# A change to a kernel

A Trainium2 kernel in raw Bass. Each change is traced through the code before it is run; then its result is given, and at the end why.

## The inputs

From the reference program:

~~~python
kernel_name = 'mk_rec_standalone_d1_rec_r8_69d5db'
_drawn_inputs = setup_inputs
def setup_inputs(seed: int=0):
    np.random.seed(seed)
    _w = jnp.asarray
    def _rec_inputs():
        import jax
        import jax.numpy as jnp
        _rk = jax.random.key(seed)
        r_target_item = -9.80646e-05 + 1.00041 * jax.random.normal(jax.random.fold_in(_rk, 1), (2048, 64), jnp.float32)
        r_history_sequence = -9.97791e-05 + 0.999858 * jax.random.normal(jax.random.fold_in(_rk, 2), (2048, 200, 64), jnp.float32)
        r_mask = jax.random.randint(jax.random.fold_in(_rk, 3), (2048, 1, 200), 0, 2, jnp.int32)
        return (r_target_item, r_history_sequence, r_mask)
    r_target_item, r_history_sequence, r_mask = _rec_inputs()
    def _L0_rec_setup():
        import jax, jax.numpy as jnp
        import numpy as np
        INPUT_DIM = 64
        ATTN_DIM = 128
        SCALE = ATTN_DIM ** 0.5
        key = jax.random.key(seed)
        k1, k2, k3, k4, k5, k6, k7 = jax.random.split(key, 7)
        B, L = (1024, 200)
        target_item = jax.random.normal(k1, (B, INPUT_DIM), dtype=jnp.float32)
        history_sequence = jax.random.normal(k2, (B, L, INPUT_DIM), dtype=jnp.float32)
        mask = jax.random.randint(k3, (B, 1, L), 0, 2, dtype=jnp.int32)
        s = 1.0 / np.sqrt(INPUT_DIM)
        W_q = jax.random.normal(k4, (INPUT_DIM, ATTN_DIM), dtype=jnp.float32) * s
        W_k = jax.random.normal(k5, (INPUT_DIM, ATTN_DIM), dtype=jnp.float32) * s
        W_v = jax.random.normal(k6, (INPUT_DIM, ATTN_DIM), dtype=jnp.float32) * s
        W_o = jax.random.normal(k7, (ATTN_DIM, INPUT_DIM), dtype=jnp.float32) * (1.0 / np.sqrt(ATTN_DIM))
        return {'target_item': target_item, 'history_sequence': history_sequence, 'mask': mask, 'W_q': W_q, 'W_k': W_k, 'W_v': W_v, 'W_o': W_o}
    _L0_rec_all = _L0_rec_setup()
    _L0_rec_in = {k: v for k, v in _L0_rec_all.items() if k in ('W_q', 'W_k', 'W_v', 'W_o')}
    del _L0_rec_all
    return {'r_target_item': r_target_item, 'r_history_sequence': r_history_sequence, 'r_mask': r_mask, 'L0_rec_W_q': _L0_rec_in['W_q'], 'L0_rec_W_k': _L0_rec_in['W_k'], 'L0_rec_W_v': _L0_rec_in['W_v'], 'L0_rec_W_o': _L0_rec_in['W_o']}
def setup_inputs(seed=0):
    import zlib
    import numpy as np
    out = dict(_drawn_inputs(seed))
    spreads = {}
    factors = {}
    for name, (base, spread) in spreads.items():
        noise = np.random.default_rng([zlib.crc32(name.encode()), seed]).standard_normal(out[name].shape)
        drawn = base * np.exp(spread * noise) if base else spread * noise
        out[name] = jnp.asarray(drawn.astype(out[name].dtype))
    for name, factor in factors.items():
        out[name] = (out[name] * factor).astype(out[name].dtype)
    return out
~~~

## The kernel

This version passes the check below. Lines that stand in the diff are not repeated here, as marked.

~~~python
from contextlib import ExitStack
import concourse.bass as bass
from concourse import mybir
F32 = mybir.dt.float32
I32 = mybir.dt.int32
ALU = mybir.AluOpType
ACT = mybir.ActivationFunctionType
AX_X = mybir.AxisListType.X
P = 128
B, L, D, A = 2048, 200, 64, 128
SCALE = float(A) ** 0.5
BLOCKS = B // P
DIRECT = BLOCKS // 4
WINDOWS = BLOCKS - DIRECT
TILES, STEPS, PAIRS, PAR = 4, 4, 4, 2
TP = STEPS * PAIRS
L0, L1, LR = 128, 64, 8
COLS = P // TILES
CHUNKS = WINDOWS * STEPS
# ... lines 20 to 32 stand in the diff
        def bank(name):
            return ctx.enter_context(nc.psum_tensor(name, [P, 512], F32))
        def sem(name):
            return ctx.enter_context(nc.semaphore(name))
        hist = sb("hist", [P, STEPS, TILES, 2, 2 * L])
        h0 = sb("h0", [P, STEPS, TILES, PAIRS * P])
        h1 = sb("h1", [P, TILES, STEPS, 2 * P])
        hr = sb("hr", [P, TILES, P])
        rest = sb("rest", [P, TILES, TP, LR])
        g_all = sb("g_all", [P, WINDOWS * P])
        g_cols = sb("g_cols", [P, TILES, STEPS, 2, COLS])
        tgt = sb("tgt", [P, BLOCKS, D])
        tgt_t = sb("tgt_t", [D, B])
        msk = sb("msk", [P, L], I32)
        const = sb("const", [P, C_END])
        w0 = sb("w0", [P, TILES, STEPS, COLS])
        w1 = sb("w1", [P, 2, TILES, COLS])
        wr = sb("wr", [P, TILES, COLS])
        msk_own = sb("msk_own", [P, 2 * L])
        masked = sb("masked", [P, 2 * L])
        att = sb("att", [P, 3 * P])
        picked = sb("picked", [P, 18, D])
        csum = sb("csum", [P, P])
        csum_t = sb("csum_t", [D, P])
        dhist = sb("dhist", [P, STEPS, CHUNK, D])
        dmask = sb("dmask", [P, WINDOWS, STEPS * CHUNK], I32)
        dg = sb("dg", [P, WINDOWS + 1, D])
        dg_now = sb("dg_now", [P, 2, D])
        by_g = sb("by_g", [P, 2, CHUNK, D])
        by_a = sb("by_a", [P, 2, CHUNK, D])
        dscore = sb("dscore", [P, CHUNK])
        dmasked = sb("dmasked", [P, CHUNK])
        datt = sb("datt", [P, 2, CHUNK])
# ... lines 66 to 74 stand in the diff
        ba = [bank("ba0"), bank("ba1")]
        bd = [bank("bd0"), bank("bd1")]
        ps_at = ps_misc[:, 0:3 * P]
# ... lines 78 to 84 stand in the diff
        g_placed = sem("g_placed")
        rest_copied = sem("rest_copied")
        scored = sem("scored")
        msk_placed, masked_done, att_ready = sem("msk_placed"), sem("masked_done"), sem("att_ready")
        at_done = sem("at_done")
        weights_placed = sem("weights_placed")
        ctx_done, ctx_read = sem("ctx_done"), sem("ctx_read")
        csum_ready = sem("csum_ready")
        dloaded = [sem(f"direct_loaded{s}") for s in range(STEPS)]
# ... lines 94 to 103 stand in the diff
        block = ctx.enter_context(nc.Block())
        @block.sync
        def _(sp):
            def value(x):
                return x if isinstance(x, int) else sp.snap(x)
            def load(block, s, half):
                sp.dma_start(hist[:, s, 2 * half:2 * half + 2].rearrange("p t q l -> p (t q l)"),
                             history[bass.ds(block, 1), half].rearrange("o p n -> (o p) n")).then_inc(loaded[s][half], 16)
            def load_direct(block, s):
                sp.dma_start(dhist[:, s].rearrange("p l d -> p (l d)"),
                             direct[bass.ds(block, 1)].rearrange("o p n -> (o p) n")).then_inc(dloaded[s], 16)
            def load_mask(row):
                sp.dma_start(msk[:], mask[bass.ds(row, P), :]).then_inc(msk_loaded, 16)
            def store(w, row):
                sp.dma_start(out[bass.ds(row, P), :], tgt[:, bass.ds(w, 1), :].rearrange("p o d -> p (o d)")).then_inc(out_stored, 16)
            def window(w):
                last = w - 1
                for s in range(STEPS):
                    if s == STEPS - 1:
                        row, placed = value(w * P), value(w)
                        sp.wait_ge(msk_placed, placed)
                        load_mask(row)
                    block = value(w * STEPS + s)
                    filled = value(last * ACT_N + index(ACT_FILLS, "F4", s) + 1)
                    sp.wait_ge(act_filled, filled)
                    load(block, s, 0)
# ... lines 130 to 151 stand in the diff
                w2, row = value(w - 2), value((w - 2) * P)
# ... lines 153 to 166 stand in the diff
            nc.gpsimd.memset(g_cols[:], 0.0).then_inc(zeroed, 1)
            nc.gpsimd.memset(w0[:], 0.0).then_inc(zeroed, 1)
            def times_g(w, s):
                n, b = w * STEPS + s, s % 2
                pool.wait_ge(dloaded[s], (w + 1) * 16)
                ge(pool, dscored, n - 1)
                pool.wait_ge(dg_set, w * 2 + b + 1)
                nc.gpsimd.tensor_tensor(by_g[:, b], dhist[:, s], dg_now[:, b].rearrange("p (o d) -> p o d", o=1).broadcast_to([P, CHUNK, D]),
                                        ALU.mult).then_inc(by_g_done, 1)
            def times_a(w, s):
                n, b = w * STEPS + s, s % 2
                pool.wait_ge(datt_done, n + 1)
# ... lines 179 to 185 stand in the diff
                    times_a(0, s - 1)
            with pool.Fori(1, WINDOWS) as w:
                for s in range(STEPS):
                    times_g(w, s)
                    if s > 0:
                        times_a(w, s - 1)
                    else:
                        times_a(w - 1, STEPS - 1)
            times_a(WINDOWS - 1, STEPS - 1)
        @block.scalar
        def _(act):
            def place_g(w):
                for par in range(PAR):
                    rows = slice(par * D, (par + 1) * D)
                    if isinstance(w, int):
                        src = g_all[rows, w * P:(w + 1) * P]
                    else:
                        src = g_all[rows, bass.ds(w * P, P)]
                    src = src.rearrange("p (t u i r) -> p t u i r", t=TILES, u=STEPS * 2, i=2)[:, :, :, :, par]
                    flat = g_cols[rows].rearrange("p t s q c -> p t (s q c)")
                    dst = bass.AP(flat.tensor, flat.offset + par,
                                  [flat.ap[0], [STEPS * 2 * COLS, TILES], [COLS + 4, STEPS * 2], [2, 2]])
                    last = nc.scalar.copy(dst, src)
                last.then_inc(g_placed, 1)
            def place_mask(w):
                act.wait_ge(msk_loaded, (w + 1) * 16)
                ge(act, masked_done, w)
                at = 0
                for cut, n in CUTS:
                    for i in range(2):
                        last = nc.scalar.activation(msk_own[:, cut + i * n:cut + (i + 1) * n], msk[:, at:at + n], ACT.Copy,
                                                    scale=const[:, C_SELS + i:C_SELS + i + 1])
                    at += n
                last.then_inc(msk_placed, 1)
            def copy_rest(w, s):
                for half in range(2):
                    act.wait_ge(loaded[s][half], (w + 1) * 16)
                if s == 0:
                    ge(act, act_filled, w * ACT_N)
                nc.scalar.copy(rest[:, :, s * PAIRS:(s + 1) * PAIRS, :].rearrange("p t (q i) l -> p t q (i l)", i=2),
                               hist[:, s, :, :, 2 * (L0 + L1):2 * L]).then_inc(rest_copied, 1)
            def window(w, more):
                k = 0
                for name, s, b in ACT_FILLS:
                    if name == "F0" and s == STEPS - 1 and more:
                        act.wait_ge(scored, w + 1)
                        place_g(w + 1)
                    if name == "F1":
                        copy_rest(w, s)
                    if name == "F3" and s == 0:
                        place_mask(w)
                    k += 1
                    act.wait_ge(act_filled, w * ACT_N + k)
                    if name == "F4":
                        dst = h1[:, 0:2, s, :]
                        src = ba[b][:].rearrange("p (t n) -> p t n", t=2)
                    elif name == "FR":
                        dst, src = hr[:].rearrange("p t n -> p (t n)"), ba[b][:]
                    else:
                        dst = h0[:, s, int(name[1]), :]
# ... lines 246 to 287 stand in the diff
                nc.vector.tensor_reduce(dscore[:], by_g[:, b], AX_X, ALU.add).then_inc(dscored, 1)
                dve.wait_ge(dscored, n + 1)
                m = dmask[:, w, s * CHUNK:(s + 1) * CHUNK] if isinstance(w, int) else \
                    dmask[:, bass.ds(w, 1), s * CHUNK:(s + 1) * CHUNK].rearrange("p o l -> p (o l)")
                nc.vector.tensor_tensor(dmasked[:], dscore[:], m, ALU.mult).then_inc(dmasked_done, 1)
                dve.wait_ge(dmasked_done, n + 1)
                ge(dve, by_a_done, n - 1)
                nc.vector.tensor_scalar(datt[:, b], dmasked[:], 0.0, None, ALU.max).then_inc(datt_done, 1)
            def add_up(w, s):
                n, b = w * STEPS + s, s % 2
# ... lines 298 to 311 stand in the diff
                    i = index(fills, name, s)
                    b = fills[i][2]
                    dve.wait_ge(dve_filled, base + i + 1)
                    if name == "F5":
                        op = nc.vector.tensor_copy(h1[:, 2:4, s, :], bd[b][:].rearrange("p (t n) -> p t n", t=2))
                    elif name == "CT":
# ... lines 318 to 329 stand in the diff
                dve.wait_ge(msk_placed, w + 1)
                nc.vector.tensor_tensor(masked[:], ps_score[:, 0:2 * L], msk_own[:], ALU.mult).then_inc(masked_done, 1)
                dve.wait_ge(masked_done, w + 1)
                for k, (cut, n) in enumerate(CUTS):
                    a, b = (masked[:, cut + i * n:cut + (i + 1) * n].rearrange("p (o l) -> p o l", o=1).broadcast_to([P, P // n, n])
                            for i in range(2))
                    op = nc.vector.tensor_tensor(att[:, k * P:(k + 1) * P].rearrange("p (o l) -> p o l", l=n), a, b, ALU.add)
# ... lines 337 to 343 stand in the diff
                nc.vector.tensor_scalar(dst, ps_at[:, 0:P].rearrange("p (t s k) -> p t s k", t=TILES, s=STEPS),
                                        0.0, None, ALU.max)
                for sp_ in range(2):
                    nc.vector.scalar_tensor_tensor(
                        out=w1[:, sp_], in0=ps_at[:, P:2 * P].rearrange("p (t c) -> p t c", t=TILES), scalar=0.0,
                        in1=const[:, C_SEL1 + sp_ * COLS:C_SEL1 + (sp_ + 1) * COLS].rearrange("p (o c) -> p o c", o=1).broadcast_to([P, TILES, COLS]),
                        op0=ALU.max, op1=ALU.mult)
                nc.vector.scalar_tensor_tensor(
# ... lines 352 to 361 stand in the diff
                    r = nc.vector.tensor_tensor(picked[:, at:at + n, :], ps.rearrange("p (k d) -> p k d", d=D),
                                                const[:, c:c + n].rearrange("p (k o) -> p k o", o=1).broadcast_to([P, n, D]),
                                                ALU.mult)
                    r.then_inc(ctx_read, 1)
                dve.wait_ge(ctx_read, w * 3)
                nc.vector.tensor_reduce(csum[:, 0:D], picked[:].rearrange("p k d -> p d k"), AX_X, ALU.add).then_inc(csum_ready, 1)
            def finish(w, filled):
# ... lines 369 to 374 stand in the diff
                op = nc.vector.tensor_tensor(t, bd[1][:, 0:D], t, ALU.add)
                op.then_inc(dve_emptied, 1)
            nc.vector.memset(csum[:], 0.0).then_inc(csum_ready, 1)
            window(0, False)
# ... lines 379 to 431 stand in the diff
                        pe.wait_ge(loaded[s][half], (w + 1) * 16)
                if s == 0 and q == 0:
                    pe.wait_ge(g_placed, w + 1)
                    ge(pe, masked_done, w)
                for t in range(TILES):
                    r = nc.tensor.matmul(ps_score[t * COLS:(t + 1) * COLS, 0:2 * L], g_cols[:, t, s, q, :],
                                         hist[:, s, t, q, :],
                                         start=(s == 0 and q == 0), stop=(s == STEPS - 1 and q == 1),
                                         tile_position=(0, t * COLS))
                if s == STEPS - 1 and q == 1:
                    r.then_inc(scored, 1)
            def sum0(w, s):
                pe.wait_ge(act_emptied, (w - 1) * ACT_N + index(ACT_FILLS, "F3", s) + 1)
                for t in range(TILES):
                    nc.tensor.matmul(ps_c0[t * COLS:(t + 1) * COLS, :], w0[:, t, s, :], h0[:, s, t, :],
                                     start=(s == 0), stop=(s == STEPS - 1), tile_position=(0, t * COLS))
            def sum1(w, j):
                pe.wait_ge(act_emptied, (w - 1) * ACT_N + index(ACT_FILLS, "F4", 2 * j + 1) + 1)
                pe.wait_ge(dve_emptied, (w - 1) * DVE_N + index(DVE_FILLS, "F5", 2 * j + 1) + 1)
                for t in range(TILES):
                    nc.tensor.matmul(ps_c1[t * COLS:(t + 1) * COLS, :], w1[:, j, t, :],
                                     h1[:, t, 2 * j:2 * j + 2, :].rearrange("p s n -> p (s n)"),
                                     start=(j == 0), stop=(j == 1), tile_position=(0, t * COLS))
            def sum_rest(w):
                pe.wait_ge(act_emptied, w * ACT_N)
                for t in range(TILES):
                    r = nc.tensor.matmul(ps_cr[t * COLS:(t + 1) * COLS, :], wr[:, t, :], hr[:, t, :],
                                         start=True, stop=True, tile_position=(0, t * COLS))
                r.then_inc(ctx_done, 1)
            def before_sums(w):
                pe.wait_ge(weights_placed, w)
                ge(pe, ctx_read, (w - 1) * 3)
            def free(w, fills, n, emptied, banks, name, s):
                i = index(fills, name, s)
                b = fills[i][2]
                last = max(k for k in range(-n, i) if fills[k % n][2] == b)
                ge(pe, emptied, w * n + last + 1)
                return banks[b]
            def act_bank(w, name, s):
                return free(w, ACT_FILLS, ACT_N, act_emptied, ba, name, s)
            def dve_bank(w, name, s):
                return free(w, DVE_FILLS, DVE_N, dve_emptied, bd, name, s)
            def turn0(w, s, t):
                ps = act_bank(w, f"F{t}", s)
                for r in range(PAIRS):
                    op = nc.tensor.transpose(ps[:, r * P:(r + 1) * P], hist[:, s, t, r // 2, r % 2 * L0:(r % 2 + 1) * L0], ident)
                op.then_inc(act_filled, 1)
            def turn1(w, s, half):
                if not half:
                    pe.wait_ge(rest_copied, w * STEPS + s + 1)
                ps = dve_bank(w, "F5", s) if half else act_bank(w, "F4", s)
                for k in range(4):
                    t, c = 2 * half + k // 2, k % 2
                    op = nc.tensor.transpose(ps[:, k * P:(k + 1) * P], hist[:, s, t, c, 2 * L0:2 * (L0 + L1)], ident)
                op.then_inc(dve_filled if half else act_filled, 1)
            def turn_rest(w):
                pe.wait_ge(rest_copied, (w + 1) * STEPS)
                ps = act_bank(w, "FR", STEPS - 1)
                for t in range(TILES):
                    op = nc.tensor.transpose(ps[:, t * P:(t + 1) * P], rest[:, t, :, :].rearrange("p r l -> p (r l)"), ident)
                op.then_inc(act_filled, 1)
            def turn_weights(w):
                pe.wait_ge(att_ready, w + 1)
                ge(pe, ctx_read, w * 3)
                for k in range(len(CUTS)):
                    op = nc.tensor.transpose(ps_at[:, k * P:(k + 1) * P], att[:, k * P:(k + 1) * P], ident)
                op.then_inc(at_done, 1)
            def csum_turn(w, b):
                pe.wait_ge(csum_ready, w + 1)
                nc.tensor.transpose(b[:, 0:P], csum[:], ident).then_inc(dve_filled, 1)
            def out_product(b, emptied):
                pe.wait_ge(dve_emptied, emptied)
                nc.tensor.matmul(b[:, 0:D], csum_t[:], m_out[:], start=True, stop=True).then_inc(dve_filled, 1)
            def window(w, sums, more):
                for s in range(STEPS):
                    last = s == STEPS - 1
                    ahead = (lambda q: score(w, s + 1, q)) if not last else (lambda q: score(w + 1, 0, q))
                    if sums:
                        if s == 0:
                            before_sums(w)
                            sum0(w, 0)
                        elif s == 1:
                            sum0(w, 1)
                            sum0(w, 2)
                        elif s == 2:
                            sum1(w, 1)
                            sum_rest(w)
                    turn0(w, s, 0)
                    turn0(w, s, 1)
                    if sums:
                        if s == 0:
                            sum1(w, 0)
                        elif s == 1:
                            sum0(w, 3)
                    if last:
                        csum_turn(w, dve_bank(w, "CT", s))
                    turn1(w, s, 0)
                    turn0(w, s, 2)
                    if last:
                        turn_weights(w)
                    if more or not last:
                        ahead(0)
                    turn0(w, s, 3)
                    turn1(w, s, 1)
                    if last:
                        out_product(dve_bank(w, "OUT", s), w * DVE_N + index(DVE_FILLS, "CT", s) + 1)
# ... lines 538 to 546 stand in the diff
            window(WINDOWS - 1, True, False)
            w = WINDOWS
            before_sums(w)
            for s in range(STEPS):
                sum0(w, s)
# ... lines 552 to 568 stand in the diff
    p = np.arange(P)
    c[:, C_ID:C_ID + P] = np.eye(P)
    b = p % COLS
    s, pr, par = b // 8, b // 2 % PAIRS, b % 2
    c[p, C_SELS + pr % 2] = 1
    c[p, C_SELC + pr * 2 + par] = 1
    c[p, C_SELD + (s % 2) * 4 + (pr // 2) * 2 + par] = 1
    c[p, C_SELE + par] = 1
    col = np.arange(COLS)
    for j in range(2):
        c[:, C_SEL1 + j * COLS:C_SEL1 + (j + 1) * COLS] = (col // 16 == j) & (col // 2 % 2 == (p // L1)[:, None])
    c[:, C_SELR:C_SELR + COLS] = col // 2 == (p // LR)[:, None]
    return c
def kernel(**inputs):
    import numpy as np
    import concourse.bacc as bacc
    from concourse.bass_utils import run_bass_kernel_spmd
    nc = bacc.Bacc("TRN2", target_bir_lowering=False, num_devices=1)
    history = np.asarray(inputs["r_history_sequence"])
    hist = history[:WINDOWS * P].reshape(WINDOWS, TILES, STEPS, 2, 2, PAR, L, D)
    hist = hist.transpose(0, 2, 5, 7, 1, 3, 4, 6)
    laid, at = [], 0
    for _, n in CUTS:
        laid.append(hist[..., at:at + n].reshape(WINDOWS * STEPS, P, TILES, 2, 2 * n))
        at += n
    hist = np.concatenate(laid, axis=-1).reshape(WINDOWS * STEPS, P, 2, TILES * 2 * L)
    hist = np.ascontiguousarray(hist.transpose(0, 2, 1, 3))
    direct = np.zeros((DIRECT, P, BLOCK_CHUNKS * CHUNK, D), history.dtype)
    direct[:, :, :L] = history[WINDOWS * P:].reshape(DIRECT, P, L, D)
    direct = direct.reshape(DIRECT, P, BLOCK_CHUNKS, CHUNK * D).transpose(0, 2, 1, 3)
    mask = np.asarray(inputs["r_mask"]).reshape(B, L)
# ... lines 600 to 615 stand in the diff
    out = nc.dram_tensor("out", (B, D), F32, kind="ExternalOutput").ap()
    attention_kernel(nc, *args, out)
    r = run_bass_kernel_spmd(nc, [arrays], core_ids=[0])
    return r.results[0]["out"]
~~~

## The check

Each version is built for the chip and then run in the instruction-level simulator with its race detector on. The run must end, and the outputs must be finite and agree with the reference within bounds. A version can fail by a data race, a semaphore race, a deadlock, NaN or inf, wrong values, a read of memory that it has not written, or a refusal by the build. The simulator fills memory that was never written with NaN and refuses most reads of bytes that still belong to an earlier tile. The race detector takes semaphore waits and drains, with what follows from them, as order. Queue order serves between TensorE's matmuls and transposes, except in the row-tile case below; on another engine it does not order a compute instruction's write after an earlier compute instruction's read, whatever the distance. It also counts as data races, when nothing orders them, two engines on one PSUM bank and 32-partition quadrant, reads included; two matmuls from different row tiles of one tiling mode into one bank and quadrant; and two Pool instructions in which different Q7 cores both read or both write the same 16 partitions, the cores being counted from each operand's start partition. A wait on an engine's compute instruction covers its earlier compute instructions. Most reads of SBUF or PSUM bytes last written under another tensor's name are refused, padding included.

## Change 1, to the kernel above

~~~diff
--- before.py
+++ after.py
@@ -20,13 +20,15 @@
 CHUNK = -(-L * DIRECT // CHUNKS)
 BLOCK_CHUNKS = CHUNKS // DIRECT
 assert CHUNK * BLOCK_CHUNKS >= L
+LOAD_BEHIND = 2
+WEIGH_BEHIND = 2
 CUTS = ((0, L0), (2 * L0, L1), (2 * (L0 + L1), LR))
 C_ID, C_SELS, C_SELC, C_SELD, C_SELE, C_SEL1, C_SELR, C_END = 0, 128, 130, 138, 146, 148, 212, 244
 ACT_ORDER = [(f"F{f}", s) for s in range(STEPS) for f in (0, 1, 4, 2, 3)] + [("FR", STEPS - 1)]
 ACT_FILLS = [(name, s, k % 2) for k, (name, s) in enumerate(ACT_ORDER)]
 DVE_FILLS = [("F5", 0, 0), ("F5", 1, 1), ("F5", 2, 0), ("CT", 3, 1), ("F5", 3, 0), ("OUT", 3, 1)]
 ACT_N, DVE_N = len(ACT_FILLS), len(DVE_FILLS)
-def attention_kernel(nc, target, history, direct, mask, direct_mask, wq, wk, wv, wo, consts, out):
+def attention_kernel(nc, target, target_t, history, direct, mask, direct_mask, weights, consts, out):
     with ExitStack() as ctx:
         def sb(name, shape, dt=F32):
             return ctx.enter_context(nc.sbuf_tensor(name, shape, dt))
@@ -66,9 +68,8 @@
         parts = sb("parts", [P, WINDOWS, STEPS, D])
         dsum = sb("dsum", [P, DIRECT, D])
         dsum_t = sb("dsum_t", [D, DIRECT, P])
-        wq_s, wk_s, wv_s = sb("wq_s", [D, A]), sb("wk_s", [D, A]), sb("wv_s", [D, A])
-        wo_s = sb("wo_s", [A, D])
-        w_t = sb("w_t", [A, 3, D])
+        w_s = sb("w_s", [A, 4, D])
+        warm = sb("warm", [P, 1])
         m_score = sb("m_score", [D, 2, D])
         m_out = sb("m_out", [D, D])
         ps_score, ps_c0, ps_c1, ps_misc = bank("ps_score"), bank("ps_c0"), bank("ps_c1"), bank("ps_misc")
@@ -78,7 +79,8 @@
         ps_cr = ps_misc[:, 3 * P:4 * P]
         ident = const[:, C_ID:C_ID + P]
         loaded = [[sem(f"hist_loaded{s}{half}") for half in range(2)] for s in range(STEPS)]
-        small_loaded, tgt_loaded, msk_loaded = sem("small_loaded"), sem("tgt_loaded"), sem("msk_loaded")
+        weights_loaded, tgt_t_loaded, const_loaded = sem("weights_loaded"), sem("tgt_t_loaded"), sem("const_loaded")
+        tgt_loaded, msk_loaded = sem("tgt_loaded"), sem("msk_loaded")
         out_stored = sem("out_stored")
         zeroed = sem("zeroed")
         prep_pe, prep_done = sem("prep_pe"), sem("prep_done")
@@ -94,10 +96,16 @@
         dmask_loaded, dg_set = sem("dmask_loaded"), sem("dg_set")
         by_g_done, dscored, dmasked_done, datt_done = sem("by_g_done"), sem("dscored"), sem("dmasked_done"), sem("datt_done")
         by_a_done, part_done, dsum_done = sem("by_a_done"), sem("part_done"), sem("dsum_done")
+        dsum_turned, dsum_copied, dproduct_done = sem("dsum_turned"), sem("dsum_copied"), sem("dproduct_done")
+        direct_done, window_done = sem("direct_done"), sem("window_done")
         act_filled, act_emptied = sem("act_filled"), sem("act_emptied")
         dve_filled, dve_emptied = sem("dve_filled"), sem("dve_emptied")
         def index(fills, name, s):
             return next(i for i, x in enumerate(fills) if x[0] == name and x[1] == s)
+        def back(w, s, n):
+            if s < n:
+                w, s = w - 1, s + STEPS
+            return None if isinstance(w, int) and w < 0 else (w, s - n)
         def ge(eng, s, value):
             if not isinstance(value, int) or value > 0:
                 eng.wait_ge(s, value)
@@ -130,22 +138,27 @@
                     filled = value(last * DVE_N + index(DVE_FILLS, "F5", s) + 1)
                     sp.wait_ge(dve_filled, filled)
                     load(block, s, 1)
-                    direct_after(last, s)
-            def direct_after(w, s):
+                    direct_beside(w, s)
+            def direct_beside(w, s):
+                if back(w, s, LOAD_BEHIND) is None:
+                    return
+                w, s = back(w, s, LOAD_BEHIND)
                 block = value(w * STEPS + s)
                 if not isinstance(w, int) or w > 0:
                     taken = value((w - 1) * STEPS + s + 1)
                     sp.wait_ge(by_a_done, taken)
                 load_direct(block, s)
-            for dst, src in ((wq_s, wq), (wk_s, wk), (wv_s, wv), (wo_s, wo), (const, consts)):
-                sp.dma_start(dst[:], src).then_inc(small_loaded, 16)
-            sp.dma_start(tgt[:], target.rearrange("(w p) d -> p w d", p=P)).then_inc(tgt_loaded, 16)
+            sp.dma_start(w_s[:].rearrange("a k d -> a (k d)"), weights).then_inc(weights_loaded, 16)
+            sp.dma_start(tgt_t[:], target_t).then_inc(tgt_t_loaded, 16)
+            sp.dma_start(const[:], consts).then_inc(const_loaded, 16)
             for s in range(STEPS):
                 load(s, s, 0)
                 load(s, s, 1)
                 if s == 0:
                     load_mask(0)
-                    sp.dma_start(dmask[:], direct_mask).then_inc(dmask_loaded, 16)
+                direct_beside(0, s)
+            sp.dma_start(dmask[:].rearrange("p w l -> p (w l)"), direct_mask).then_inc(dmask_loaded, 16)
+            sp.dma_start(tgt[:].rearrange("p w d -> p (w d)"), target).then_inc(tgt_loaded, 16)
             window(1)
             with sp.Fori(2, WINDOWS) as w:
                 window(w)
@@ -153,14 +166,14 @@
                 complete = value((w - 1) * DVE_N + index(DVE_FILLS, "OUT", STEPS - 1) + 1)
                 sp.wait_ge(dve_emptied, complete)
                 store(w2, row)
-            for s in range(STEPS):
-                direct_after(WINDOWS - 1, s)
+            for s in range(LOAD_BEHIND):
+                direct_beside(WINDOWS, s)
             sp.wait_ge(dve_emptied, (WINDOWS - 1) * DVE_N + index(DVE_FILLS, "OUT", STEPS - 1) + 1)
             store(WINDOWS - 2, (WINDOWS - 2) * P)
-            sp.wait_ge(dve_emptied, WINDOWS * DVE_N + 2)
+            sp.wait_ge(direct_done, 1)
+            sp.dma_start(out[WINDOWS * P:B, :].rearrange("(w p) d -> p w d", p=P), tgt[:, WINDOWS:BLOCKS, :]).then_inc(out_stored, 16)
+            sp.wait_ge(window_done, 1)
             store(WINDOWS - 1, (WINDOWS - 1) * P)
-            sp.wait_ge(dve_emptied, WINDOWS * DVE_N + 4)
-            sp.dma_start(out[WINDOWS * P:B, :].rearrange("(w p) d -> p w d", p=P), tgt[:, WINDOWS:BLOCKS, :]).then_inc(out_stored, 16)
             sp.wait_ge(out_stored, 16 * (WINDOWS + 1))
         @block.gpsimd
         def _(pool):
@@ -179,7 +192,6 @@
                 ge(pool, part_done, n - 1)
                 nc.gpsimd.tensor_tensor(by_a[:, b], dhist[:, s], datt[:, b].rearrange("p (l o) -> p l o", o=1).broadcast_to([P, CHUNK, D]),
                                         ALU.mult).then_inc(by_a_done, 1)
-            pool.wait_ge(prep_done, 5)
             for s in range(STEPS):
                 times_g(0, s)
                 if s > 0:
@@ -246,42 +258,41 @@
                         src = ba[b][:]
                     nc.scalar.copy(dst, src).then_inc(act_emptied, 1)
             act.wait_ge(zeroed, 2)
-            act.wait_ge(small_loaded, 16 * 5)
+            nc.scalar.copy(warm[:], w0[:, 0, 0, 0:1])
+            act.wait_ge(prep_done, 2)
+            place_g(0)
+            act.wait_ge(const_loaded, 16)
             act.wait_ge(prep_done, 5)
-            place_g(0)
             window(0, True)
             with act.Fori(1, WINDOWS - 1) as w:
                 window(w, True)
             window(WINDOWS - 1, False)
+            act.wait_ge(dsum_turned, 1)
+            nc.scalar.copy(dsum_t[:].rearrange("p k n -> p (k n)"), bd[0][0:D, :]).then_inc(dsum_copied, 1)
         @block.vector
         def _(dve):
             dve.wait_ge(zeroed, 2)
             dve.wait_ge(prep_pe, 1)
-            nc.vector.tensor_copy(w_t[:].rearrange("a k d -> a (k d)"), ba[0][:, 0:3 * D]).then_inc(prep_done, 1)
-            dve.wait_ge(prep_pe, 2)
             nc.vector.tensor_scalar(m_score[:], ba[1][0:D, 0:D].rearrange("p (o d) -> p o d", o=1).broadcast_to([D, 2, D]),
                                     1.0 / SCALE, None, ALU.mult)
             nc.vector.tensor_copy(m_out[:], ba[1][0:D, D:2 * D]).then_inc(prep_done, 1)
-            for q in range(4):
-                dve.wait_ge(prep_pe, 3 + q)
-                op = nc.vector.tensor_copy(tgt_t[:, q * 512:(q + 1) * 512], (ba + bd)[q][0:D, :])
-            op.then_inc(prep_done, 1)
-            for q in range(3):
-                dve.wait_ge(prep_pe, 7 + q)
-                op = nc.vector.tensor_copy(g_all[:, q * 512:(q + 1) * 512], (ba + bd)[q][:])
-            op.then_inc(prep_done, 1)
-            dve.wait_ge(prep_pe, 10)
+            dve.wait_ge(prep_pe, 2)
+            nc.vector.tensor_copy(g_all[:, 0:512], ba[0][:]).then_inc(prep_done, 1)
+            dve.wait_ge(prep_pe, 3)
             nc.vector.memset(dg[:, WINDOWS], 0.0)
             nc.vector.tensor_copy(dg[:, 0:WINDOWS].rearrange("p (k r) d -> p k r d", k=DIRECT),
-                                  bd[1][:, 0:DIRECT * D].rearrange("p (k o d) -> p k o d", k=DIRECT, o=1)
+                                  ba[1][:, P:P + DIRECT * D].rearrange("p (k o d) -> p k o d", k=DIRECT, o=1)
                                   .broadcast_to([P, DIRECT, WINDOWS // DIRECT, D])).then_inc(prep_done, 1)
-            dve.wait_ge(dmask_loaded, 16)
-            dve.wait_ge(prep_done, 5)
+            for q in (1, 2):
+                dve.wait_ge(prep_pe, 3 + q)
+                nc.vector.tensor_copy(g_all[:, q * 512:(q + 1) * 512], bd[q - 1][:]).then_inc(prep_done, 1)
             for b in range(2):
                 nc.vector.tensor_copy(dg_now[:, b], dg[:, 0, :]).then_inc(dg_set, 1)
             def weigh(w, s):
                 n, b = w * STEPS + s, s % 2
                 dve.wait_ge(by_g_done, n + 1)
+                if isinstance(w, int) and n == 0:
+                    dve.wait_ge(dmask_loaded, 16)
                 if s >= 2 and not (isinstance(w, int) and w == WINDOWS - 1):
                     g = dg[:, w + 1, :] if isinstance(w, int) else dg[:, bass.ds(w + 1, 1), :].rearrange("p o d -> p (o d)")
                     nc.vector.tensor_scalar(dg_now[:, b], g, 1.0, None, ALU.mult).then_inc(dg_set, 1)
@@ -298,14 +309,14 @@
                 dve.wait_ge(by_a_done, n + 1)
                 dst = parts[:, w, s, :] if isinstance(w, int) else parts[:, bass.ds(w, 1), s, :].rearrange("p o d -> p (o d)")
                 nc.vector.tensor_reduce(dst, by_a[:, b].rearrange("p l d -> p d l"), AX_X, ALU.add).then_inc(part_done, 1)
-            def weigh_before(w, s):
-                if not isinstance(w, int) or w > 0:
-                    weigh(w - 1, s)
-            def add_up_before(w, s):
-                if s > 0 and (not isinstance(w, int) or w > 0):
-                    add_up(w - 1, s - 1)
-                elif not isinstance(w, int) or w > 1:
-                    add_up(w - 2, STEPS - 1)
+            def weigh_behind(w, s):
+                at = back(w, s, WEIGH_BEHIND)
+                if at is not None:
+                    weigh(*at)
+            def add_up_behind(w, s):
+                at = back(w, s, WEIGH_BEHIND + 1)
+                if at is not None:
+                    add_up(*at)
             def window(w, sums):
                 base, fills = w * DVE_N, DVE_FILLS
                 def empty(name, s):
@@ -318,12 +329,12 @@
                         op = nc.vector.tensor_copy(csum_t[:], bd[b][0:D, 0:P])
                     op.then_inc(dve_emptied, 1)
                 for s in range(STEPS - 1):
-                    weigh_before(w, s)
+                    weigh_behind(w, s)
                     if s == STEPS - 2 and sums:
                         pick(w)
                         empty("F5", s)
                     else:
-                        add_up_before(w, s)
+                        add_up_behind(w, s)
                         empty("F5", s)
                 s = STEPS - 1
                 dve.wait_ge(scored, w + 1)
@@ -337,7 +348,7 @@
                 op.then_inc(att_ready, 1)
                 empty("CT", s)
                 if sums:
-                    add_up_before(w, s - 1)
+                    add_up_behind(w, s - 1)
                 dve.wait_ge(at_done, w + 1)
                 flat = w0[:].rearrange("p t s c -> p t (s c)")
                 dst = bass.AP(flat.tensor, flat.offset, [flat.ap[0], [STEPS * COLS, TILES], [COLS + 8, STEPS], [1, 8]])
@@ -352,10 +363,10 @@
                     out=wr[:], in0=ps_at[:, 2 * P:3 * P].rearrange("p (t c) -> p t c", t=TILES), scalar=0.0,
                     in1=const[:, C_SELR:C_SELR + COLS].rearrange("p (o c) -> p o c", o=1).broadcast_to([P, TILES, COLS]),
                     op0=ALU.max, op1=ALU.mult).then_inc(weights_placed, 1)
-                weigh_before(w, s)
+                weigh_behind(w, s)
                 empty("F5", s)
                 finish(w, base + index(fills, "OUT", s) + 1)
-                add_up_before(w, s)
+                add_up_behind(w, s)
             def pick(w):
                 dve.wait_ge(ctx_done, w)
                 for at, n, ps, c in ((0, 8, ps_c0[:], C_SELC), (8, 8, ps_c1[:], C_SELD), (16, 2, ps_cr, C_SELE)):
@@ -369,6 +380,7 @@
                 dve.wait_ge(dve_filled, filled)
                 if isinstance(w, int) and w == 0:
                     nc.vector.tensor_copy(picked[:, 0, :], bd[1][:, 0:D]).then_inc(dve_emptied, 1)
+                    dve.wait_ge(tgt_loaded, 16)
                     return
                 last = w - 1
                 t = tgt[:, last, :] if isinstance(last, int) else tgt[:, bass.ds(last, 1), :].rearrange("p o d -> p (o d)")
@@ -379,53 +391,45 @@
             window(1, True)
             with dve.Fori(2, WINDOWS) as w:
                 window(w, True)
-            add_up(WINDOWS - 2, STEPS - 1)
-            weigh(WINDOWS - 1, 0)
-            weigh(WINDOWS - 1, 1)
-            add_up(WINDOWS - 1, 0)
-            pick(WINDOWS)
-            weigh(WINDOWS - 1, 2)
-            n = WINDOWS * DVE_N
-            dve.wait_ge(dve_filled, n + 1)
-            nc.vector.tensor_copy(csum_t[:], bd[1][0:D, 0:P]).then_inc(dve_emptied, 1)
-            finish(WINDOWS, n + 2)
-            add_up(WINDOWS - 1, 1)
-            weigh(WINDOWS - 1, 3)
-            add_up(WINDOWS - 1, 2)
-            add_up(WINDOWS - 1, 3)
-            dve.wait_ge(part_done, CHUNKS)
-            for k in range(DIRECT):
+            def sum_block(k):
                 span = WINDOWS // DIRECT
                 nc.vector.tensor_reduce(dsum[:, k, :], parts[:, k * span:(k + 1) * span].rearrange("p w s d -> p d (w s)"),
                                         AX_X, ALU.add).then_inc(dsum_done, 1)
-            dve.wait_ge(dve_filled, n + 3)
-            nc.vector.tensor_copy(dsum_t[:].rearrange("p k n -> p (k n)"), bd[0][0:D, :]).then_inc(dve_emptied, 1)
-            dve.wait_ge(dve_filled, n + 4)
+            dve.wait_ge(part_done, (DIRECT - 1) * BLOCK_CHUNKS)
+            weigh_behind(WINDOWS, 0)
+            add_up_behind(WINDOWS, 0)
+            weigh_behind(WINDOWS, 1)
+            for k in range(DIRECT - 1):
+                sum_block(k)
+            add_up_behind(WINDOWS, 1)
+            add_up_behind(WINDOWS, 2)
+            dve.wait_ge(part_done, CHUNKS)
+            sum_block(DIRECT - 1)
+            pick(WINDOWS)
+            dve.wait_ge(dproduct_done, 1)
             nc.vector.tensor_tensor(tgt[:, WINDOWS:BLOCKS, :], bd[1][:, 0:DIRECT * D].rearrange("p (k d) -> p k d", d=D),
-                                    tgt[:, WINDOWS:BLOCKS, :], ALU.add).then_inc(dve_emptied, 1)
+                                    tgt[:, WINDOWS:BLOCKS, :], ALU.add).then_inc(direct_done, 1)
+            n = WINDOWS * DVE_N
+            dve.wait_ge(dve_filled, n + 1)
+            nc.vector.tensor_copy(csum_t[:], ba[0][0:D, 0:P]).then_inc(dve_emptied, 1)
+            dve.wait_ge(dve_filled, n + 2)
+            nc.vector.tensor_tensor(tgt[:, WINDOWS - 1, :], ba[1][:, 0:D], tgt[:, WINDOWS - 1, :], ALU.add).then_inc(window_done, 1)
         @block.tensor
         def _(pe):
-            pe.wait_ge(small_loaded, 16 * 5)
-            for k, m in enumerate((wq_s, wk_s, wv_s)):
-                r = nc.tensor.transpose(ba[0][:, k * D:(k + 1) * D], m[:], ident[0:D, 0:D])
-            r.then_inc(prep_pe, 1)
+            pe.wait_ge(weights_loaded, 16)
+            nc.tensor.matmul(ba[1][0:D, 0:D], w_s[:, 0, :], w_s[:, 1, :], start=True, stop=True)
+            nc.tensor.matmul(ba[1][0:D, D:2 * D], w_s[:, 2, :], w_s[:, 3, :], start=True, stop=True).then_inc(prep_pe, 1)
             pe.wait_ge(prep_done, 1)
-            nc.tensor.matmul(ba[1][0:D, 0:D], w_t[:, 0, :], w_t[:, 1, :], start=True, stop=True)
-            nc.tensor.matmul(ba[1][0:D, D:2 * D], w_t[:, 2, :], wo_s[:], start=True, stop=True).then_inc(prep_pe, 1)
-            pe.wait_ge(prep_done, 2)
-            pe.wait_ge(tgt_loaded, 16)
-            for q in range(4):
-                for j in range(4):
-                    r = nc.tensor.transpose((ba + bd)[q][0:D, j * P:(j + 1) * P], tgt[:, q * 4 + j, :], ident)
-                r.then_inc(prep_pe, 1)
-            pe.wait_ge(prep_done, 3)
-            for q in range(3):
-                nc.tensor.matmul((ba + bd)[q][:], m_score[:].rearrange("p o d -> p (o d)"),
+            pe.wait_ge(tgt_t_loaded, 16)
+            for q, b in enumerate((ba[0], bd[0], bd[1])):
+                nc.tensor.matmul(b[:], m_score[:].rearrange("p o d -> p (o d)"),
                                  tgt_t[:, q * 512:(q + 1) * 512], start=True, stop=True).then_inc(prep_pe, 1)
-            for k in range(DIRECT):
-                rows = (WINDOWS + k) * P
-                op = nc.tensor.matmul(bd[1][:, k * D:(k + 1) * D], tgt_t[:, rows:rows + P], m_score[:, 0, :], start=True, stop=True)
-            op.then_inc(prep_pe, 1)
+                if q == 0:
+                    for k in range(DIRECT):
+                        rows = (WINDOWS + k) * P
+                        op = nc.tensor.matmul(ba[1][:, P + k * D:P + (k + 1) * D], tgt_t[:, rows:rows + P], m_score[:, 0, :],
+                                              start=True, stop=True)
+                    op.then_inc(prep_pe, 1)
             def score(w, s, q):
                 if q == 0:
                     for half in range(2):
@@ -538,9 +542,10 @@
                         turn_rest(w)
                     if more or not last:
                         ahead(1)
-            pe.wait_ge(prep_done, 5)
             score(0, 0, 0)
             score(0, 0, 1)
+            pe.wait_ge(prep_done, 5)
+            pe.wait_ge(const_loaded, 16)
             window(0, False, True)
             with pe.Fori(1, WINDOWS - 1) as w:
                 window(w, True, True)
@@ -552,17 +557,17 @@
             sum1(w, 0)
             sum1(w, 1)
             sum_rest(w)
-            n = w * DVE_N
-            csum_turn(w, bd[1])
-            out_product(bd[1], n + 1)
             pe.wait_ge(dsum_done, DIRECT)
+            pe.wait_ge(dve_emptied, w * DVE_N)
             for k in range(DIRECT):
                 op = nc.tensor.transpose(bd[0][0:D, k * P:(k + 1) * P], dsum[:, k, :], ident)
-            op.then_inc(dve_filled, 1)
-            pe.wait_ge(dve_emptied, n + 3)
+            op.then_inc(dsum_turned, 1)
+            pe.wait_ge(dsum_copied, 1)
             for k in range(DIRECT):
                 op = nc.tensor.matmul(bd[1][:, k * D:(k + 1) * D], dsum_t[:, k, :], m_out[:], start=True, stop=True)
-            op.then_inc(dve_filled, 1)
+            op.then_inc(dproduct_done, 1)
+            csum_turn(w, ba[0])
+            out_product(ba[1], w * DVE_N + 1)
 def constants():
     import numpy as np
     c = np.zeros((P, C_END), np.float32)
@@ -600,16 +605,17 @@
     direct_mask = np.zeros((DIRECT, P, BLOCK_CHUNKS * CHUNK), mask.dtype)
     direct_mask[:, :, :L] = mask[WINDOWS * P:].reshape(DIRECT, P, L)
     direct_mask = direct_mask.transpose(1, 0, 2).reshape(P, WINDOWS, STEPS * CHUNK)
+    target = np.asarray(inputs["r_target_item"]).reshape(B, D)
+    wq, wk, wv, wo = (np.asarray(inputs[f"L0_rec_W_{x}"]) for x in "qkvo")
+    weights = np.stack([wq.T, wk.T, wv.T, wo], axis=1)
     arrays = {
-        "target": np.ascontiguousarray(inputs["r_target_item"]),
+        "target": np.ascontiguousarray(target.reshape(BLOCKS, P, D).transpose(1, 0, 2)).reshape(P, BLOCKS * D),
+        "target_t": np.ascontiguousarray(target.T),
         "history": hist,
         "direct": np.ascontiguousarray(direct).reshape(CHUNKS, P, CHUNK * D),
         "mask": np.ascontiguousarray(mask),
-        "direct_mask": np.ascontiguousarray(direct_mask),
-        "wq": np.ascontiguousarray(inputs["L0_rec_W_q"]),
-        "wk": np.ascontiguousarray(inputs["L0_rec_W_k"]),
-        "wv": np.ascontiguousarray(inputs["L0_rec_W_v"]),
-        "wo": np.ascontiguousarray(inputs["L0_rec_W_o"]),
+        "direct_mask": np.ascontiguousarray(direct_mask).reshape(P, CHUNKS * CHUNK),
+        "weights": np.ascontiguousarray(weights).reshape(A, 4 * D),
         "consts": constants(),
     }
     args = [nc.dram_tensor(n, a.shape, mybir.dt.from_np(a.dtype), kind="ExternalInput").ap() for n, a in arrays.items()]
~~~

### Trace

1. Hunks in order.
- Constants `LOAD_BEHIND = 2`, `WEIGH_BEHIND = 2`, and the signature gains `target_t` and `weights`.
- SBUF: wq_s, wk_s, wv_s, wo_s and w_t go; `w_s [A,4,D]` and `warm [P,1]` come.
- Semaphores: small_loaded is split in three; dsum_turned, dsum_copied, dproduct_done, direct_done and window_done are new; `back` is a helper.
- SP: direct loads run two steps behind; DMA order and final stores change.
- Pool: `pool.wait_ge(prep_done, 5)` is removed.
- ACT: warm copy, earlier place_g(0), final dsum_t copy from bd[0].
- DVE: shorter preparation, moved dmask wait, weigh and add_up fewer steps behind, new tail.
- PE: preparation without transposes, score(0) earlier, new tail through ba[0] and ba[1].
- Host: new layouts of target, weights and direct_mask.

2. Numbers: WINDOWS = 12, DIRECT = 4, CHUNKS = 48, CHUNK = 17, BLOCK_CHUNKS = 12, DVE_N = 6. SBUF falls: 2560 bytes of weights (three times 512, less for nothing else, plus 256 and 768) become 1024 + 4. Space is no issue.

3. Host layouts. `np.stack([wq.T, wk.T, wv.T, wo], axis=1)` gives (128,4,64), reshaped to (128,256). The dict order target, target_t, history, direct, mask, direct_mask, weights, consts equals the signature. target becomes (128,1024) in p, block, d order, as tgt wants. direct_mask is (128,816) = 12 x 68. All match. The product with lhsT = wq.T and rhs = wk.T is Wq·Wk^T, and the second is Wv·Wo, as before.

4. SP direct loads. In the prologue s = 2 and 3 give back(0,2,2) = (0,0) and (0,1). window(1) loads (0,2), (0,3), (1,0), (1,1); (1,0) waits by_a_done >= 1. In the loop at w = 2, s = 0: (1,2), waiting by_a_done >= 3. window(11) ends at (11,1), and `direct_beside(WINDOWS, s)` gives (11,2) and (11,3) with 43 and 44. All 48 chunks are loaded once. Slot reuse follows times_a of the same slot, with times_g before it on Pool and covered by that wait.

5. Could the two-step lag deadlock? Numbering steps m, SP loads hist m after fills of step m-4, then direct m-2, which needs by_a of chunk m-6. DVE weighs chunk m-6 at step m-4. DVE at step m weighs chunk m-2, which SP loads after step m-4 work. times_g(n) needs dscored n-1 and datt of earlier chunks; times_a(n-1) needs part_done n-2, given by add_up up to n-3, done before weigh(n). No cycle is found.

6. Coverage of weigh and add_up. window(0): weigh(0,0), weigh(0,1), add_up(0,0). window(1): weigh (0,2), (0,3), (1,0), (1,1); add_up (0,1), (0,2), (0,3), (1,0). The loop's symbolic weigh with s >= 2 reaches w-1 = 10, so dg index 11. The tail does weigh (11,2), (11,3) and add_up (11,1), (11,2), (11,3). Total 48 each. `dve.wait_ge(part_done, 36)` covers the parts of blocks 0 to 2, and 48 covers the last.

7. PE preparation. ba[1] gets both products, prep_pe = 1. DVE reads them and prep_done reaches 1. Then ba[0] (prep_pe 2), ba[1] columns 128 to 383 (3), bd[0] (4), bd[1] (5). The write of ba[1] follows `pe.wait_ge(prep_done, 1)`, which covers both DVE reads. DVE waits 2, 3, then `3 + q` = 4 and 5. Bank sharing is ordered.

8. ACT. `nc.scalar.copy(warm[:], w0[:, 0, 0, 0:1])` reads bytes Pool zeroed, after zeroed 2. place_g(0) reads g_all columns 0 to 127, written before prep_done 2; DVE's later writes are other columns. place_g(1) follows prep_done 5. The later DVE write of w0 follows msk_placed, issued by ACT after the warm read.

9. const readers. ACT waits const_loaded; PE waits before window(0), and score(0,0,·) needs no identity. DVE's first const read comes after at_done, whose chain includes PE's wait on const. tgt's first DVE read is in finish(1), after the tgt_loaded wait in finish(0). dmask is waited for at n = 0.

10. Removed waits on Pool: times_g waits on dloaded and dg_set, and dg_set comes from the copies that write dg_now. That is sufficient for dg_now.

11. Removed wait on DVE. Before, `dve.wait_ge(prep_done, 5)` stood between the write of dg and `nc.vector.tensor_copy(dg_now[:, b], dg[:, 0, :])`. Now the dg write raises prep_done to 3, two g_all copies follow, and dg is read with no wait on prep_done. Does another chain close it? The waits after the write are prep_pe 4 and 5. Those matmuls waited only for `prep_done, 1` and tgt_t_loaded. ACT waits 2 or 5 and increments nothing that DVE waits for here. So no semaphore path leads from the dg write to its read.

12. Does queue order close it? The Trainium skill on VectorE says the DRAIN does not make a same-engine read-after-write safe without a semaphore; it also measured that one intervening DVE op removed the stale read. Two copies of 512 columns stand between, so values would most likely be right. The race check, however, takes waits and drains as order and, among compute instructions, gives queue order only to TensorE's matmuls and transposes, except in the row-tile case. By that rule the write of dg[:, 0, :] and the two reads are unordered on every schedule. How it treats a distant read after a write is not spelled out as fully as the write after a read.

13. Later reads of dg in weigh are closed: DVE waited by_g_done, Pool waited dg_set, and dg_set was raised by an instruction after the dg write.

14. Tail. PE waits dsum_done 4 and dve_emptied 72, transposes into bd[0]; ACT copies; PE writes bd[1]; csum_turn writes ba[0] after dsum_copied, which covers all ACT reads of ba. DVE runs pick(12) before `dve.wait_ge(dproduct_done, 1)`, making csum_ready 13. dve_filled 73, dve_emptied 73 and dve_filled 74 match. No hang.

15. Stores: 10 in the loop, then block 10, the direct four, block 11: 13 x 16 = 208, the value waited for.

16. Step 2's weight sum is corrected: 3 x 512 + 256 + 768 = 2560 bytes, so the growth is still negative.

17. Weighing: everything closes by a line except the DVE read of dg after its own write, whose wait was removed and which no chain replaces. The forecast is a reported data race on dg in the preparation; the doubt is whether two intervening instructions count as order for a read after a write.

Verdict before the run: it fails with a data race (chance of passing: 40 in 100).

### Result

The version failed with a data race.

~~~text
RaceCondition: Single-core race (core 0)
READ(dg) without proper synchronization with prior op WRITE(dg) which is DVE instruction #5, but this READ is only synchronized with DVE instructions through #2.
Prior Instruction I-624 : DVE TensorCopy out=[dt.float32@dg_set:[[832, 128], [1, 768]]] in=[dt.float32@ba1_set+128:[[512, 128], [64, 4], [0, 3], [1, 64]]]  update:S[prep_done]++1
Current Instruction I-629 : DVE TensorCopy out=[dt.float32@dg_now_set:[[128, 128], [1, 64]]] in=[dt.float32@dg_set:[[832, 128], [1, 64]]]  update:S[dg_set]++1
~~~

## Trying a fix

Step 11 found it: the prior write I-624, DVE instruction #5, raises prep_done to 3, and I-629 is the first dg_now copy. The order through #2 is PE's wait for prep_done 1. Restoring the dropped wait on 5 immediately before the copies orders both dg reads.

~~~diff
--- before.py
+++ after.py
@@ -287,4 +287,5 @@
                 dve.wait_ge(prep_pe, 3 + q)
                 nc.vector.tensor_copy(g_all[:, q * 512:(q + 1) * 512], bd[q - 1][:]).then_inc(prep_done, 1)
+            dve.wait_ge(prep_done, 5)
             for b in range(2):
                 nc.vector.tensor_copy(dg_now[:, b], dg[:, 0, :]).then_inc(dg_set, 1)
~~~

The wait covers the dg write and both later g_all copies. DVE itself supplies all five increments before reaching it, and the PE products they need wait only for prep_done 1 and tgt_t_loaded, so no cycle appears. Pool's removed wait and the delayed dmask wait stay as changed. The remaining risk is a fault in the two-step lag or the new tail that this early stop hid; the printed chains there close. Chance of passing: 88 in 100.

The patched version passed the check.

The run confirms that the restored wait closes the race; the patched version was not run on a chip. The wait orders more than needed: 3 already covers the `dg` write, while 5 also holds the `dg_now` copies for both later `g_all` copies. "wait only for prep_done 1 and tgt_t_loaded" omits `weights_loaded`, on which the products behind the first increment wait. The rest of the change stays.

## Why change 1 failed

The rule comes from the check's statement: waits and drains are order, and queue order serves between TensorE's matmuls and transposes, except in the row-tile case. The message confirms it for a DVE read after a write. Before the change, DVE's wait on its own `prep_done` protected the pair. The Trainium skill measured that one intervening DVE op removes the stale read; two stand here, so likely only the checker objects. This kernel was not run on a chip.

The trace in hindsight. The forecast was right, and step 11 decided it. Steps 12 and 17 left open whether two intervening DVE instructions count as order for a read after a write; the result settles that the checker does not count them. Step 14's chain on `bd` and `ba` and step 15's count, 13 x 16 = 208, agree with the patched version, which passed.

To carry over. When a preparation sequence is trimmed and a wait on an engine's own semaphore disappears, list every pair of accesses to the same bytes that it ordered, at least one of them a write, and trace which instruction of that engine the remaining waits really reach back to. Between compute instructions, queue order alone closes such a pair in the check only between TensorE's matmuls and transposes, and not between two matmuls from different row tiles of one tiling mode into one bank and quadrant.
